# Reworked start-up of the conditional residual kernel: batches 0 and 1 ramped together, loads split over two queues, matmul terms regrouped

A Trainium2 kernel in raw Bass, reviewed for correctness before it was run.

## The reference

~~~python
import numpy as np
import jax
import jax.numpy as jnp
def _softmax(x, axis=-1):
    return jax.nn.softmax(x, axis=axis)
def _gelu(x):
    return jax.nn.gelu(x, approximate=True)
def _silu(x):
    return jax.nn.silu(x)
def _sigmoid(x):
    return jax.nn.sigmoid(x)
def _layernorm(x, axis=-1, eps=1e-05):
    m = jnp.mean(x, axis=axis, keepdims=True)
    v = jnp.var(x, axis=axis, keepdims=True)
    return (x - m) / jnp.sqrt(v + eps)
def _scatter_add(tgt, idx, src, axis=0):
    return tgt.at[idx].add(src)
def _segment_sum(src, seg, n):
    return jax.ops.segment_sum(src, seg, n)
kernel_name = 'mk_cond_resid_d2_seqx_r4_ebd33e'
def setup_inputs(seed: int=0):
    np.random.seed(seed)
    _w = jnp.asarray
    def _rec_inputs():
        import jax
        import jax.numpy as jnp
        _rk = jax.random.key(seed)
        x = 7.22e-05 + 1 * jax.random.normal(jax.random.fold_in(_rk, 1), (8, 512, 256), jnp.float32)
        _lenS = 512 - jax.random.randint(jax.random.fold_in(_rk, 7), (8,), 0, max(1, 512 // 4) + 1, jnp.int32)
        _lenS2 = 512 - jax.random.randint(jax.random.fold_in(_rk, 8), (8,), 0, max(1, 512 // 4) + 1, jnp.int32)
        cond_8 = jax.random.uniform(jax.random.fold_in(_rk, 11), (8, 8), jnp.float32, 0.0, 0.999837)
        return (x, cond_8)
    x, cond_8 = _rec_inputs()
    def _L0_cond_setup():
        import jax, jax.numpy as jnp
        import numpy as np
        key = jax.random.key(seed)
        k1, k2, k3, k4, k5 = jax.random.split(key, 5)
        B, N, T, O, G = (32, 64, 256, 256, 8)
        x = jax.random.normal(k1, (B, N, T), dtype=jnp.float32)
        y = jax.random.uniform(k2, (B, G), dtype=jnp.float32)
        weight = jax.random.normal(k3, (G, O, T), dtype=jnp.float32) * (1.0 / np.sqrt(T))
        mask = jax.random.uniform(k4, (O, T), dtype=jnp.float32)
        bias = jax.random.normal(k5, (O,), dtype=jnp.float32)
        return {'x': x, 'y': y, 'weight': weight, 'mask': mask, 'bias': bias}
    _L0_cond_all = _L0_cond_setup()
    _L0_cond_in = {k: v for k, v in _L0_cond_all.items() if k in ('weight', 'mask', 'bias')}
    del _L0_cond_all
    def _L1_cond_setup():
        import jax, jax.numpy as jnp
        import numpy as np
        R = 16
        ALPHA = 32.0
        SCALING = ALPHA / R
        key = jax.random.key(seed)
        ks = jax.random.split(key, 6)
        B, T, C, O, E = (16, 375, 256, 256, 8)
        x = jax.random.normal(ks[0], (B, T, C), dtype=jnp.float32)
        w = jax.random.uniform(ks[1], (B, E), dtype=jnp.float32)
        W_base = jax.random.normal(ks[2], (O, C), dtype=jnp.float32) * 0.02
        b_base = jax.random.normal(ks[3], (O,), dtype=jnp.float32) * 0.02
        As = jax.random.normal(ks[4], (E, R, C), dtype=jnp.float32) * 0.02
        Bs = jax.random.normal(ks[5], (E, O, R), dtype=jnp.float32) * 0.02
        return {'x': x, 'w': w, 'W_base': W_base, 'b_base': b_base, 'As': As, 'Bs': Bs}
    _L1_cond_all = _L1_cond_setup()
    _L1_cond_in = {k: v for k, v in _L1_cond_all.items() if k in ('W_base', 'b_base', 'As', 'Bs')}
    del _L1_cond_all
    return {'x': x, 'cond_8': cond_8, 'L0_cond_weight': _L0_cond_in['weight'], 'L0_cond_mask': _L0_cond_in['mask'], 'L0_cond_bias': _L0_cond_in['bias'], 'L1_cond_W_base': _L1_cond_in['W_base'], 'L1_cond_b_base': _L1_cond_in['b_base'], 'L1_cond_As': _L1_cond_in['As'], 'L1_cond_Bs': _L1_cond_in['Bs']}
def reference(x, cond_8, L0_cond_weight, L0_cond_mask, L0_cond_bias, L1_cond_W_base, L1_cond_b_base, L1_cond_As, L1_cond_Bs):
    import jax
    import jax.numpy as jnp
    def _L0_cond_ref(x, y, weight, mask, bias):
        import jax, jax.numpy as jnp
        import numpy as np
        masked_w = weight * mask[None, :, :]
        w_bot = jnp.einsum('bg,got->bot', y, masked_w)
        return jnp.einsum('bnt,bot->bno', x, w_bot) + bias
    def _L1_cond_ref(x, w, W_base, b_base, As, Bs):
        import jax, jax.numpy as jnp
        import numpy as np
        R = 16
        ALPHA = 32.0
        SCALING = ALPHA / R
        out = jnp.einsum('btc,oc->bto', x, W_base) + b_base
        h = jnp.einsum('btc,erc->bter', x, As)
        lora = jnp.einsum('bter,eor,be->bto', h, Bs, w)
        return out + lora * SCALING
    x = x + _L0_cond_ref(x, cond_8, L0_cond_weight, L0_cond_mask, L0_cond_bias)
    x = x + _L1_cond_ref(x, cond_8, L1_cond_W_base, L1_cond_b_base, L1_cond_As, L1_cond_Bs)
    return x
_drawn_inputs = setup_inputs
def setup_inputs(seed=0):
    import zlib
    import numpy as np
    out = dict(_drawn_inputs(seed))
    spreads = {}
    factors = {'L1_cond_b_base': 5.545}
    for name, (base, spread) in spreads.items():
        noise = np.random.default_rng([zlib.crc32(name.encode()), seed]).standard_normal(out[name].shape)
        drawn = base * np.exp(spread * noise) if base else spread * noise
        out[name] = jnp.asarray(drawn.astype(out[name].dtype))
    for name, factor in factors.items():
        out[name] = (out[name] * factor).astype(out[name].dtype)
    return out
~~~

## The kernel before

This version passed the check below.

~~~python
import concourse.bass as bass
from concourse import mybir
from contextlib import ExitStack
def conditional_residual_kernel(nc: bass.Bass, head: bass.AP, rest: bass.AP, packs: bass.AP, lora_in: bass.AP,
                                base: bass.AP, rows: bass.AP, xT: bass.AP, outT: bass.AP):
    f32 = mybir.dt.float32
    f32r = mybir.dt.float32r
    bf16 = mybir.dt.bfloat16
    ALU = mybir.AluOpType
    ACT = mybir.ActivationFunctionType
    P = 128
    NB, _, XW = xT.shape
    NT = 2
    TOK = XW // NT
    C = base.shape[1] // NT
    H = P
    NG = 8
    TB = P // NG
    KQ = 2
    TQ = KQ * TB
    NQ = C // TQ
    MIXW = P
    EXPW = KQ * C
    PACKW = EXPW + NT * TQ
    SCALING = 32.0 / 16
    EARLY = 6
    LEAD = 4
    XBUF = 4
    W1BUF = 4
    WARM = 24
    assert packs.shape == (NQ - 1, P, PACKW)
    OB0, OB1, OA, OBT = NB, NB + NT, NB + 2 * NT, NB + 2 * NT + C
    with ExitStack() as ctx:
        def sb(name, shape, dt=f32):
            return ctx.enter_context(nc.sbuf_tensor(name, shape, dt))
        def pb(name, shape):
            return ctx.enter_context(nc.psum_tensor(name, shape, f32))
        def sem(name):
            return ctx.enter_context(nc.semaphore(name))
        packs_sb = sb("packs_sb", [P, MIXW + NQ * PACKW])
        mix = packs_sb[:, 0:MIXW]
        def pack(q):
            at = MIXW + q * PACKW
            return (packs_sb[:, at:at + EXPW].rearrange("p (k c) -> p k c", k=KQ),
                    packs_sb[:, at + EXPW:at + PACKW].rearrange("p (j t) -> p j t", j=NT))
        lora_sb = sb("lora_sb", [P, OBT + C])
        cond_er = lora_sb[:, 0:NB]
        bias0 = lora_sb[:, OB0:OB0 + NT]
        bias1 = lora_sb[:, OB1:OB1 + NT]
        A_er = lora_sb[:, OA:OA + C]
        B_er = lora_sb[:, OBT:OBT + C]
        base_sb = sb("base_sb", [P, NT, C])
        rows_sb = sb("rows_sb", [P, NT + 1, C])
        base_rows = rows_sb[:, 0:NT, :]
        bias0_row = rows_sb[:, NT, :]
        x_sb = sb("x_sb", [P, NB, NT, TOK])
        warm = sb("warm", [P, 128], bf16)
        ident = sb("ident", [P, P])
        row_products = sb("row_products", [P, C])
        A_bias0 = sb("A_bias0", [P, 1])
        base_bias0 = sb("base_bias0", [P, NT])
        bias_sum = sb("bias_sum", [P, NT])
        fixed_bias = sb("fixed_bias", [P, NT])
        low_bias = sb("low_bias", [P, NB])
        bias_sb = sb("bias_sb", [P, NT, NB])
        B_hi = sb("B_hi", [P, C], f32r)
        B_lo = sb("B_lo", [P, C], f32r)
        A_hi = sb("A_hi", [P, NB, C], f32r)
        A_lo = sb("A_lo", [P, NB, C], f32r)
        W1 = sb("W1", [P, W1BUF, NT, C])
        W1_hi = sb("W1_hi", [P, W1BUF, NT, C], f32r)
        W1_lo = sb("W1_lo", [P, W1BUF, NT, C], f32r)
        W0 = sb("W0", [P, NB, NT, C])
        W0_hi = sb("W0_hi", [P, 2, NT, C], f32r)
        W0_lo = sb("W0_lo", [P, 2, NT, C], f32r)
        M_hi = sb("M_hi", [P, 2, NT, C], f32r)
        M_lo = sb("M_lo", [P, 2, NT, C], f32r)
        def diagonal(b):
            return W0[:, b].rearrange("p j (k c) -> p (j k) c", k=NT)[:, 0:2 * NT:NT + 1, :]
        x_hi = sb("x_hi", [P, XBUF, NT, TOK], f32r)
        x_lo = sb("x_lo", [P, XBUF, NT, TOK], f32r)
        out_sb = sb("out_sb", [P, 2, NT, TOK])
        ps_out = [pb(f"ps_out{i}", [P, TOK]) for i in range(2 * NT)]
        ps_merge = [pb(f"ps_merge{i}", [P, NT, C]) for i in range(2)]
        ps_lora = [pb(f"ps_lora{i}", [P, NT, C]) for i in range(2)]
        ps_mix = ps_out
        ps_last = ps_lora[0][:, 0, :]
        ps_bias = ps_lora[1][:, 0, 0:NT * NB].rearrange("p (j b) -> p j b", j=NT)
        mix_in, lora_arrived, base_in, rows_in = sem("mix_in"), sem("lora_arrived"), sem("base_in"), sem("rows_in")
        pack_in = [sem(f"pack_in{q}") for q in range(NQ)]
        x_in = [sem(f"x_in{b}") for b in range(NB)]
        warm_set, ident_zero, ident_done = sem("warm_set"), sem("ident_zero"), sem("ident_done")
        base_done, dots_done, low_done, fixed_done = sem("base_done"), sem("dots_done"), sem("low_done"), sem("fixed_done")
        bias_mm, bias_done, bhi_done, blo_done = sem("bias_mm"), sem("bias_done"), sem("bhi_done"), sem("blo_done")
        ahi_done, alo_done = sem("ahi_done"), sem("alo_done")
        lora_mm, w1_done, w1hi_done, w1lo_done = sem("lora_mm"), sem("w1_done"), sem("w1hi_done"), sem("w1lo_done")
        mix_mm, w0_done, w0hi_done, w0lo_done = sem("mix_mm"), sem("w0_done"), sem("w0hi_done"), sem("w0lo_done")
        w0hi_first, w0lo_first, w0lo_early = sem("w0hi_first"), sem("w0lo_first"), sem("w0lo_early")
        xlo_first = sem("xlo_first")
        eye_first, eye_early, eye_done = sem("eye_first"), sem("eye_early"), sem("eye_done")
        merge_mm, mhi_done, mlo_done = sem("merge_mm"), sem("mhi_done"), sem("mlo_done")
        xhi_done, xlo_done = sem("xhi_done"), sem("xlo_done")
        apply_mm = sem("apply_mm")
        out_done = [sem(f"out_done{j}") for j in range(NT)]
        last_done = sem("last_done")
        stored = [[sem(f"stored{i}{j}") for j in range(NT)] for i in range(2)]
        block = ctx.enter_context(nc.Block())
        @block.sync
        def _(sp):
            def load_pack(q):
                at = MIXW + q * PACKW
                sp.dma_start(packs_sb[:, at:at + PACKW], packs[q - 1]).then_inc(pack_in[q], 16)
            cut = MIXW + C
            sp.dma_start(packs_sb[:, 0:cut], head).then_inc(mix_in, 16)
            sp.dma_start(packs_sb[:, cut:MIXW + PACKW], rest).then_inc(pack_in[0], 16)
            sp.dma_start(lora_sb[:, :], lora_in).then_inc(lora_arrived, 16)
            load_pack(1)
            load_pack(2)
            sp.dma_start(base_sb[:, :, :], base.rearrange("p (j o) -> p j o", j=NT)).then_inc(base_in, 16)
            for q in range(3, NQ):
                load_pack(q)
            for b in range(NB):
                sp.dma_start(x_sb[:, b], xT[b].rearrange("p (j n) -> p j n", j=NT)).then_inc(x_in[b], 16)
                if b == 0:
                    sp.dma_start(rows_sb[:, :, :], rows.rearrange("p (j c) -> p j c", j=NT + 1)).then_inc(rows_in, 16)
            for b in range(NB):
                for j in range(NT):
                    if b < NB - 1 or j < NT - 1:
                        sp.wait_ge(out_done[j], b + 1)
                        sp.dma_start(outT[b, j], out_sb[:, b % 2, j, :]).then_inc(stored[b % 2][j], 16)
            sp.wait_ge(last_done, 1)
            sp.dma_start(outT[NB - 1, 1, :, 0:TOK // 2],
                         out_sb[:, 1, 1, 0:TOK // 2]).then_inc(stored[1][1], 16)
            sp.wait_ge(out_done[1], NB)
            sp.dma_start(outT[NB - 1, 1, :, TOK // 2:TOK],
                         out_sb[:, 1, 1, TOK // 2:TOK]).then_inc(stored[1][1], 16)
            for i in range(2):
                for j in range(NT):
                    sp.wait_ge(stored[i][j], 16 * (NB // 2 + (i == 1 and j == 1)))
        @block.gpsimd
        def _(pool):
            pool.memset(ident[:, :], 0.0).then_inc(ident_zero, 1)
            pool.wait_ge(ident_zero, 1)
            pool.affine_select(out=ident[:, :], in_=ident[:, :], compare_op=ALU.not_equal, fill=1.0,
                               base=0, pattern=[[-1, P]], channel_multiplier=1).then_inc(ident_done, 1)
            pool.wait_ge(ident_done, 1)
            pool.wait_ge(base_in, 16)
            for j in range(NT):
                diag = base_sb[:, j, j * P:(j + 1) * P]
                pool.tensor_tensor(diag, diag, ident[:, :], ALU.add).then_inc(base_done, 1)
            def w1_lo(b):
                pool.wait_ge(w1hi_done, b + 1)
                if b >= W1BUF:
                    pool.wait_ge(merge_mm, b - W1BUF + 1)
                pool.tensor_tensor(W1_lo[:, b % W1BUF], W1[:, b % W1BUF], W1_hi[:, b % W1BUF].bitcast(f32),
                                   ALU.subtract).then_inc(w1lo_done, 1)
            def w0_lo(b):
                pool.wait_ge(w0hi_done, b + 1)
                if b >= 2:
                    pool.wait_ge(merge_mm, b - 1)
                pool.tensor_tensor(W0_lo[:, b % 2], W0[:, b], W0_hi[:, b % 2].bitcast(f32),
                                   ALU.subtract).then_inc(w0lo_done, 1)
            def eye(b):
                pool.tensor_tensor(diagonal(b), diagonal(b), ident[:, :].unsqueeze(1).to_broadcast([P, NT, P]),
                                   ALU.add).then_inc(eye_done, 1)
            w1_lo(0)
            w1_lo(1)
            pool.wait_ge(w0_done, NQ // 2)
            pool.tensor_tensor(W0[:, 0, 0, 0:H], W0[:, 0, 0, 0:H], ident[:, :], ALU.add).then_inc(eye_first, 1)
            pool.wait_ge(w0hi_first, 1)
            pool.tensor_tensor(W0_lo[:, 0, :, 0:H], W0[:, 0, :, 0:H], W0_hi[:, 0, :, 0:H].bitcast(f32),
                               ALU.subtract).then_inc(w0lo_first, 1)
            pool.wait_ge(xhi_done, 1)
            pool.tensor_tensor(x_lo[:, 0], x_sb[:, 0], x_hi[:, 0].bitcast(f32), ALU.subtract).then_inc(xlo_first, 1)
            w1_lo(2)
            pool.wait_ge(w0_done, NQ)
            eye(2)
            eye(3)
            for b in range(NB):
                if b + 2 < NB:
                    w0_lo(b + 2)
                if b + 4 < NB:
                    eye(b + 4)
                if b + 3 < NB:
                    w1_lo(b + 3)
        @block.scalar
        def _(act):
            def a_hi(b):
                nc.scalar.activation(A_hi[:, b], A_er, ACT.Copy,
                                     scale=cond_er[:, b:b + 1]).then_inc(ahi_done, 1)
            def w1_hi(b):
                act.wait_ge(w1_done, b + 1)
                if b >= W1BUF:
                    act.wait_ge(merge_mm, b - W1BUF + 1)
                nc.scalar.activation(W1_hi[:, b % W1BUF], W1[:, b % W1BUF], ACT.Copy).then_inc(w1hi_done, 1)
            def w0_hi(b):
                if b == 1:
                    act.wait_ge(eye_early, 2)
                if b >= 2:
                    act.wait_ge(eye_done, b - 1)
                    act.wait_ge(merge_mm, b - 1)
                nc.scalar.activation(W0_hi[:, b % 2], W0[:, b], ACT.Copy).then_inc(w0hi_done, 1)
            def m_hi(b):
                act.wait_ge(merge_mm, b + 1)
                if b >= 2:
                    act.wait_ge(apply_mm, 2 * (b - 1))
                nc.scalar.activation(M_hi[:, b % 2], ps_merge[b % 2][:, :, :], ACT.Copy).then_inc(mhi_done, 1)
            def split_x_hi(b):
                act.wait_ge(x_in[b], 16)
                if b >= XBUF:
                    act.wait_ge(apply_mm, 2 * (b - XBUF + 1))
                nc.scalar.activation(x_hi[:, b % XBUF], x_sb[:, b], ACT.Copy).then_inc(xhi_done, 1)
            def out0(b):
                act.wait_ge(apply_mm, 2 * b + 1)
                if b == 0:
                    act.wait_ge(bias_done, 1)
                if b >= 2:
                    act.wait_ge(stored[b % 2][0], 16 * (b // 2))
                nc.scalar.activation(out_sb[:, b % 2, 0, :], ps_out[b % 2 * NT][:, :], ACT.Identity,
                                     bias=bias_sb[:, 0, b:b + 1]).then_inc(out_done[0], 1)
            act.wait_ge(lora_arrived, 16)
            a_hi(0)
            nc.scalar.activation(B_hi[:, :], B_er, ACT.Copy, scale=SCALING).then_inc(bhi_done, 1)
            for b in range(1, EARLY):
                a_hi(b)
            w1_hi(0)
            w1_hi(1)
            act.wait_ge(eye_first, 1)
            nc.scalar.activation(W0_hi[:, 0, :, 0:H], W0[:, 0, :, 0:H], ACT.Copy).then_inc(w0hi_first, 1)
            split_x_hi(0)
            w1_hi(2)
            act.wait_ge(eye_early, 1)
            nc.scalar.activation(W0_hi[:, 0, :, H:C], W0[:, 0, :, H:C], ACT.Copy).then_inc(w0hi_done, 1)
            w0_hi(1)
            m_hi(0)
            w0_hi(2)
            split_x_hi(1)
            for b in range(NB):
                if b + 1 < NB:
                    m_hi(b + 1)
                if EARLY <= b + 5 < NB:
                    a_hi(b + 5)
                if b == 0:
                    w1_hi(3)
                if b + 2 < NB:
                    split_x_hi(b + 2)
                out0(b)
                if 4 <= b + 3 < NB:
                    w1_hi(b + 3)
                if b + 3 < NB:
                    w0_hi(b + 3)
            b = NB - 1
            act.wait_ge(apply_mm, 2 * b + 2)
            act.wait_ge(stored[b % 2][1], 16 * (b // 2))
            nc.scalar.activation(out_sb[:, b % 2, 1, 0:TOK // 2], ps_out[b % 2 * NT + 1][:, 0:TOK // 2], ACT.Identity,
                                 bias=bias_sb[:, 1, b:b + 1]).then_inc(last_done, 1)
        @block.vector
        def _(dve):
            nc.vector.memset(warm[:, :], 0.0).then_inc(warm_set, 1)
            def a_lo(b):
                dve.wait_ge(ahi_done, b + 1)
                nc.vector.scalar_tensor_tensor(out=A_lo[:, b], in0=A_er, scalar=cond_er[:, b:b + 1],
                                               in1=A_hi[:, b].bitcast(f32),
                                               op0=ALU.mult, op1=ALU.subtract).then_inc(alo_done, 1)
            def w1(b):
                dve.wait_ge(lora_mm, b + 1)
                if b >= W1BUF:
                    dve.wait_ge(w1lo_done, b - W1BUF + 1)
                nc.vector.tensor_tensor(W1[:, b % W1BUF], ps_lora[b % 2][:, :, :], base_sb[:, :, :],
                                        ALU.add).then_inc(w1_done, 1)
            def w0(q):
                dve.wait_ge(mix_mm, q + 1)
                dve.wait_ge(pack_in[q], 16)
                ts = slice(q * TQ, (q + 1) * TQ)
                nc.vector.tensor_tensor(
                    W0[:, :, :, ts].rearrange("p b j t -> p j b t"),
                    ps_mix[q % 4][:, :].rearrange("p (j b t) -> p j b t", j=NT, t=TQ),
                    pack(q)[1].unsqueeze(2).to_broadcast([P, NT, NB, TQ]),
                    ALU.mult).then_inc(w0_done, 1)
            def split_x_lo(b):
                dve.wait_ge(xhi_done, b + 1)
                if b >= XBUF:
                    dve.wait_ge(apply_mm, 2 * (b - XBUF + 1))
                nc.vector.tensor_tensor(x_lo[:, b % XBUF], x_sb[:, b], x_hi[:, b % XBUF].bitcast(f32),
                                        ALU.subtract).then_inc(xlo_done, 1)
            def m_lo(b):
                dve.wait_ge(mhi_done, b + 1)
                if b >= 2:
                    dve.wait_ge(apply_mm, 2 * (b - 1))
                nc.vector.tensor_tensor(M_lo[:, b % 2], ps_merge[b % 2][:, :, :], M_hi[:, b % 2].bitcast(f32),
                                        ALU.subtract).then_inc(mlo_done, 1)
            def out1(b):
                dve.wait_ge(apply_mm, 2 * b + 2)
                if b >= 2:
                    dve.wait_ge(stored[b % 2][1], 16 * (b // 2))
                nc.vector.tensor_scalar(out_sb[:, b % 2, 1, :], ps_out[b % 2 * NT + 1][:, :],
                                        bias_sb[:, 1, b:b + 1], None, ALU.add).then_inc(out_done[1], 1)
            def dot(row, out):
                return nc.vector.tensor_tensor_reduce(out=row_products[:, :], in0=row, in1=bias0_row, scale=1.0,
                                                      scalar=0.0, op0=ALU.mult, op1=ALU.add, accum_out=out)
            dve.wait_ge(lora_arrived, 16)
            a_lo(0)
            dve.wait_ge(bhi_done, 1)
            nc.vector.scalar_tensor_tensor(out=B_lo[:, :], in0=B_er, scalar=SCALING, in1=B_hi[:, :].bitcast(f32),
                                           op0=ALU.mult, op1=ALU.subtract).then_inc(blo_done, 1)
            a_lo(1)
            w0(0)
            a_lo(2)
            w0(1)
            dve.wait_ge(base_done, NT)
            w1(0)
            a_lo(3)
            w0(2)
            w1(1)
            w0(3)
            w0(4)
            a_lo(4)
            w1(2)
            w0(5)
            w0(6)
            w0(7)
            dve.wait_ge(w0_done, NQ)
            nc.vector.tensor_tensor(W0[:, 0, 1, H:C], W0[:, 0, 1, H:C], ident[:, :], ALU.add).then_inc(eye_early, 1)
            nc.vector.tensor_tensor(diagonal(1), diagonal(1), ident[:, :].unsqueeze(1).to_broadcast([P, NT, P]),
                                    ALU.add).then_inc(eye_early, 1)
            dve.wait_ge(w0hi_done, 1)
            nc.vector.tensor_tensor(W0_lo[:, 0, :, H:C], W0[:, 0, :, H:C], W0_hi[:, 0, :, H:C].bitcast(f32),
                                    ALU.subtract).then_inc(w0lo_early, 1)
            dve.wait_ge(w0hi_done, 2)
            nc.vector.tensor_tensor(W0_lo[:, 1], W0[:, 1], W0_hi[:, 1].bitcast(f32), ALU.subtract).then_inc(w0lo_early, 1)
            w1(3)
            m_lo(0)
            dve.wait_ge(rows_in, 16)
            dot(A_er, A_bias0[:, :]).then_inc(dots_done, 1)
            dve.wait_ge(dots_done, 1)
            nc.vector.tensor_scalar(low_bias[:, :], cond_er, A_bias0[:, :], SCALING,
                                    ALU.mult, ALU.mult).then_inc(low_done, 1)
            m_lo(1)
            split_x_lo(1)
            for j in range(NT):
                dve.wait_ge(dots_done, 1 + j)
                dot(base_rows[:, j, :], base_bias0[:, j:j + 1]).then_inc(dots_done, 1)
            nc.vector.tensor_tensor(bias_sum[:, :], bias0, bias1, ALU.add).then_inc(fixed_done, 1)
            dve.wait_ge(fixed_done, 1)
            dve.wait_ge(dots_done, 1 + NT)
            nc.vector.tensor_tensor(fixed_bias[:, :], bias_sum[:, :], base_bias0[:, :], ALU.add).then_inc(fixed_done, 1)
            dve.wait_ge(fixed_done, 2)
            dve.wait_ge(bias_mm, 1)
            for j in range(NT):
                last = nc.vector.tensor_scalar(bias_sb[:, j, :], ps_bias[:, j, :], fixed_bias[:, j:j + 1], None, ALU.add)
            last.then_inc(bias_done, 1)
            dve.wait_ge(bias_done, 1)
            for b in range(1, NB):
                out1(b - 1)
                if b + 4 < NB:
                    a_lo(b + 4)
                if b + 3 < NB:
                    w1(b + 3)
                if b + 1 < NB:
                    split_x_lo(b + 1)
                    m_lo(b + 1)
            b = NB - 1
            dve.wait_ge(apply_mm, 2 * b + 3)
            dve.wait_ge(stored[b % 2][1], 16 * (b // 2))
            nc.vector.tensor_scalar(out_sb[:, b % 2, 1, TOK // 2:TOK], ps_last,
                                    bias_sb[:, 1, b:b + 1], None, ALU.add).then_inc(out_done[1], 1)
        @block.tensor
        def _(pe):
            def product(out, terms, lo_ready=None):
                for n, (hi_l, _, hi_r, lo_r) in enumerate(terms):
                    nc.tensor.matmul(out, hi_l, hi_r, start=(n == 0), stop=False)
                    nc.tensor.matmul(out, hi_l, lo_r, start=False, stop=False)
                if lo_ready is not None:
                    pe.wait_ge(*lo_ready)
                for n, (_, lo_l, hi_r, _) in enumerate(terms):
                    mm = nc.tensor.matmul(out, lo_l, hi_r, start=False, stop=(n == len(terms) - 1))
                return mm
            def lora(b):
                pe.wait_ge(ahi_done, b + 1)
                if b == 0:
                    pe.wait_ge(blo_done, 1)
                if b >= 2:
                    pe.wait_ge(w1_done, b - 1)
                if b == 5:
                    pe.wait_ge(bias_done, 1)
                for j in range(NT):
                    cols = slice(j * P, (j + 1) * P)
                    mm = product(ps_lora[b % 2][:, j, :],
                                 [(A_hi[:, b, cols], A_lo[:, b, cols], B_hi[:, :], B_lo[:, :])],
                                 lo_ready=(alo_done, b + 1))
                mm.then_inc(lora_mm, 1)
            def mixed(q):
                if q == 0:
                    pe.wait_ge(mix_in, 16)
                else:
                    pe.wait_ge(pack_in[q], 16)
                if q >= 4:
                    pe.wait_ge(w0_done, q - 3)
                dst = ps_mix[q % 4][:, :].rearrange("p (j b k t) -> p j b k t", j=NT, k=KQ, t=TB)
                for k in range(KQ):
                    if q == 0 and k == 1:
                        pe.wait_ge(pack_in[0], 16)
                    for j in range(NT):
                        mm = nc.tensor.matmul(dst[:, j, :, k, :], pack(q)[0][:, k, j * P:(j + 1) * P], mix,
                                              start=True, stop=True)
                mm.then_inc(mix_mm, 1)
            def merge_half(b, i, lo_ready):
                rows = slice(i * P, (i + 1) * P)
                return product(ps_merge[b % 2][:, i, :],
                               [(W0_hi[:, b % 2, j, rows], W0_lo[:, b % 2, j, rows],
                                 W1_hi[:, b % W1BUF, j], W1_lo[:, b % W1BUF, j]) for j in range(NT)], lo_ready)
            def merge(b):
                pe.wait_ge(w0hi_done, b + 1)
                pe.wait_ge(w1lo_done, b + 1)
                if b >= 2:
                    pe.wait_ge(mlo_done, b - 1)
                for i in range(NT):
                    mm = merge_half(b, i, (w0lo_early, 2) if b == 1 else (w0lo_done, b - 1))
                mm.then_inc(merge_mm, 1)
            def apply(b):
                pe.wait_ge(mhi_done, b + 1)
                if b == 0:
                    pe.wait_ge(xlo_first, 1)
                else:
                    pe.wait_ge(xlo_done, b)
                m_lo_ready = (mlo_done, b + 1)
                for i in range(NT):
                    if b >= 2:
                        pe.wait_ge(out_done[i], b - 1)
                    cols = slice(i * P, (i + 1) * P)
                    whole = b < NB - 1 or i < NT - 1
                    for n in [slice(0, TOK)] if whole else [slice(0, TOK // 2), slice(TOK // 2, TOK)]:
                        bank = ps_out[b % 2 * NT + i][:, n] if n.start == 0 else ps_last
                        product(bank, [(M_hi[:, b % 2, j, cols], M_lo[:, b % 2, j, cols],
                                        x_hi[:, b % XBUF, j, n], x_lo[:, b % XBUF, j, n]) for j in range(NT)],
                                m_lo_ready).then_inc(apply_mm, 1)
            pe.wait_ge(warm_set, 1)
            for _ in range(WARM):
                nc.tensor.matmul(ps_merge[0][:, 0, 0:P], warm[:, :], warm[:, :], start=True, stop=True)
            mixed(0)
            mixed(1)
            lora(0)
            mixed(2)
            lora(1)
            mixed(3)
            mixed(4)
            lora(2)
            mixed(5)
            mixed(6)
            mixed(7)
            pe.wait_ge(w0hi_first, 1)
            pe.wait_ge(w1lo_done, 1)
            merge_half(0, 0, (w0lo_first, 1))
            lora(3)
            lora(4)
            pe.wait_ge(w0hi_done, 1)
            merge_half(0, 1, (w0lo_early, 1)).then_inc(merge_mm, 1)
            merge(1)
            pe.wait_ge(w0_done, NQ)
            apply(0)
            pe.wait_ge(w1_done, 4)
            pe.wait_ge(low_done, 1)
            for i in range(NT):
                mm = nc.tensor.matmul(ps_bias[:, i, :], B_er[:, i * P:(i + 1) * P], low_bias[:, :],
                                      start=True, stop=True)
            mm.then_inc(bias_mm, 1)
            for b in range(1, NB):
                if b + 1 < NB:
                    merge(b + 1)
                apply(b)
                if b + LEAD < NB:
                    lora(b + LEAD)
def kernel(x, cond_8, L0_cond_weight, L0_cond_mask, L0_cond_bias,
           L1_cond_W_base, L1_cond_b_base, L1_cond_As, L1_cond_Bs):
    import numpy as np
    import concourse.bacc as bacc
    from concourse.bass_utils import run_bass_kernel_spmd
    P = 128
    x, cond, weight, mask, bias0, base, bias1, As, Bs = (
        np.asarray(a) for a in (x, cond_8, L0_cond_weight, L0_cond_mask, L0_cond_bias,
                                L1_cond_W_base, L1_cond_b_base, L1_cond_As, L1_cond_Bs))
    NB, TOK, C = x.shape
    G = weight.shape[0]
    NT = C // P
    TB = P // G
    R = As.shape[1]
    def halves(a):
        return np.ascontiguousarray(a.reshape(NT, P, -1).transpose(1, 0, 2).reshape(P, -1))
    KQ = 2
    TQ = KQ * TB
    NQ = C // TQ
    mix = np.zeros((G, TB, NB, TB), cond.dtype)
    for t in range(TB):
        mix[:, t, :, t] = cond.T
    experts = weight.reshape(G, C, NQ, KQ, TB).transpose(0, 4, 2, 3, 1).reshape(P, NQ, KQ * C)
    masks = mask.reshape(NT, P, NQ, TQ).transpose(1, 2, 0, 3).reshape(P, NQ, NT * TQ)
    packs = np.concatenate([mix.reshape(P, P), np.concatenate([experts, masks], axis=2).reshape(P, -1)], axis=1)
    A_er = As.reshape(G * R, C)
    lora = np.concatenate([np.repeat(cond.T, R, axis=0), halves(bias0[:, None]), halves(bias1[:, None]),
                           A_er, Bs.transpose(0, 2, 1).reshape(G * R, C)], axis=1)
    rows = np.concatenate([halves(base), np.broadcast_to(bias0, (P, C))], axis=1)
    xT = np.ascontiguousarray(x.transpose(0, 2, 1).reshape(NB, NT, P, TOK).transpose(0, 2, 1, 3).reshape(NB, P, NT * TOK))
    cut = P + C
    first = P + packs.shape[1] // NQ - P // NQ
    arrays = {"head": packs[:, :cut], "rest": packs[:, cut:first],
              "packs": packs[:, first:].reshape(P, NQ - 1, -1).transpose(1, 0, 2), "lora": lora, "base": halves(base.T), "rows": rows, "xT": xT}
    arrays = {n: np.ascontiguousarray(a) for n, a in arrays.items()}
    nc = bacc.Bacc("TRN2", target_bir_lowering=False, num_devices=1)
    f32 = mybir.dt.float32
    args = [nc.dram_tensor(f"{n}_dram", a.shape, f32, kind="ExternalInput").ap() for n, a in arrays.items()]
    outT = nc.dram_tensor("outT_dram", (NB, NT, P, TOK), f32, kind="ExternalOutput").ap()
    conditional_residual_kernel(nc, *args, outT)
    r = run_bass_kernel_spmd(nc, [{f"{n}_dram": a for n, a in arrays.items()}], core_ids=[0])
    got = np.asarray(r.results[0]["outT_dram"])
    return np.ascontiguousarray(got.reshape(NB, C, TOK).transpose(0, 2, 1))
~~~

## The change

The change shortens the ramp before the steady loop. The first halves of the merged layer-0 weights for batches 0 and 1 are prepared in one step, the second halves follow, and `ramp_hi` and `ramp_lo` replace the one-off semaphores that served batch 0. The LoRA and base loads move to the Activation queue so that the packs stream without a break on SP. The low part of x for batch 0 moves to the Vector engine, `lora` and `w1` run earlier, and `product` issues all hi·hi terms before the hi·lo terms.

~~~diff
--- before.py
+++ after.py
@@ -26,9 +26,9 @@
     EARLY = 6
     LEAD = 4
     XBUF = 4
     W1BUF = 4
-    WARM = 24
+    WARM = 21
     assert packs.shape == (NQ - 1, P, PACKW)
     OB0, OB1, OA, OBT = NB, NB + NT, NB + 2 * NT, NB + 2 * NT + C
     with ExitStack() as ctx:
         def sb(name, shape, dt=f32):
@@ -94,11 +94,10 @@
         bias_mm, bias_done, bhi_done, blo_done = sem("bias_mm"), sem("bias_done"), sem("bhi_done"), sem("blo_done")
         ahi_done, alo_done = sem("ahi_done"), sem("alo_done")
         lora_mm, w1_done, w1hi_done, w1lo_done = sem("lora_mm"), sem("w1_done"), sem("w1hi_done"), sem("w1lo_done")
         mix_mm, w0_done, w0hi_done, w0lo_done = sem("mix_mm"), sem("w0_done"), sem("w0hi_done"), sem("w0lo_done")
-        w0hi_first, w0lo_first, w0lo_early = sem("w0hi_first"), sem("w0lo_first"), sem("w0lo_early")
-        xlo_first = sem("xlo_first")
-        eye_first, eye_early, eye_done = sem("eye_first"), sem("eye_early"), sem("eye_done")
+        ramp_hi, ramp_lo = sem("ramp_hi"), sem("ramp_lo")
+        eye_first, eye_second, eye_done = sem("eye_first"), sem("eye_second"), sem("eye_done")
         merge_mm, mhi_done, mlo_done = sem("merge_mm"), sem("mhi_done"), sem("mlo_done")
         xhi_done, xlo_done = sem("xhi_done"), sem("xlo_done")
         apply_mm = sem("apply_mm")
         out_done = [sem(f"out_done{j}") for j in range(NT)]
@@ -112,13 +111,9 @@
                 sp.dma_start(packs_sb[:, at:at + PACKW], packs[q - 1]).then_inc(pack_in[q], 16)
             cut = MIXW + C
             sp.dma_start(packs_sb[:, 0:cut], head).then_inc(mix_in, 16)
             sp.dma_start(packs_sb[:, cut:MIXW + PACKW], rest).then_inc(pack_in[0], 16)
-            sp.dma_start(lora_sb[:, :], lora_in).then_inc(lora_arrived, 16)
-            load_pack(1)
-            load_pack(2)
-            sp.dma_start(base_sb[:, :, :], base.rearrange("p (j o) -> p j o", j=NT)).then_inc(base_in, 16)
-            for q in range(3, NQ):
+            for q in range(1, NQ):
                 load_pack(q)
             for b in range(NB):
                 sp.dma_start(x_sb[:, b], xT[b].rearrange("p (j n) -> p j n", j=NT)).then_inc(x_in[b], 16)
                 if b == 0:
@@ -154,27 +149,23 @@
                     pool.wait_ge(merge_mm, b - W1BUF + 1)
                 pool.tensor_tensor(W1_lo[:, b % W1BUF], W1[:, b % W1BUF], W1_hi[:, b % W1BUF].bitcast(f32),
                                    ALU.subtract).then_inc(w1lo_done, 1)
             def w0_lo(b):
-                pool.wait_ge(w0hi_done, b + 1)
-                if b >= 2:
-                    pool.wait_ge(merge_mm, b - 1)
+                pool.wait_ge(w0hi_done, b - 1)
+                pool.wait_ge(merge_mm, b - 1)
                 pool.tensor_tensor(W0_lo[:, b % 2], W0[:, b], W0_hi[:, b % 2].bitcast(f32),
                                    ALU.subtract).then_inc(w0lo_done, 1)
             def eye(b):
                 pool.tensor_tensor(diagonal(b), diagonal(b), ident[:, :].unsqueeze(1).to_broadcast([P, NT, P]),
                                    ALU.add).then_inc(eye_done, 1)
             w1_lo(0)
+            pool.wait_ge(w0_done, NQ // 2)
+            pool.tensor_tensor(W0[:, 0:2, 0, 0:H], W0[:, 0:2, 0, 0:H], ident[:, :].unsqueeze(1).to_broadcast([P, 2, P]),
+                               ALU.add).then_inc(eye_first, 1)
             w1_lo(1)
-            pool.wait_ge(w0_done, NQ // 2)
-            pool.tensor_tensor(W0[:, 0, 0, 0:H], W0[:, 0, 0, 0:H], ident[:, :], ALU.add).then_inc(eye_first, 1)
-            pool.wait_ge(w0hi_first, 1)
-            pool.tensor_tensor(W0_lo[:, 0, :, 0:H], W0[:, 0, :, 0:H], W0_hi[:, 0, :, 0:H].bitcast(f32),
-                               ALU.subtract).then_inc(w0lo_first, 1)
-            pool.wait_ge(xhi_done, 1)
-            pool.tensor_tensor(x_lo[:, 0], x_sb[:, 0], x_hi[:, 0].bitcast(f32), ALU.subtract).then_inc(xlo_first, 1)
             w1_lo(2)
             pool.wait_ge(w0_done, NQ)
+            pool.wait_ge(xlo_done, 1)
             eye(2)
             eye(3)
             for b in range(NB):
                 if b + 2 < NB:
@@ -193,13 +184,10 @@
                 if b >= W1BUF:
                     act.wait_ge(merge_mm, b - W1BUF + 1)
                 nc.scalar.activation(W1_hi[:, b % W1BUF], W1[:, b % W1BUF], ACT.Copy).then_inc(w1hi_done, 1)
             def w0_hi(b):
-                if b == 1:
-                    act.wait_ge(eye_early, 2)
-                if b >= 2:
-                    act.wait_ge(eye_done, b - 1)
-                    act.wait_ge(merge_mm, b - 1)
+                act.wait_ge(eye_done, b - 1)
+                act.wait_ge(merge_mm, b - 1)
                 nc.scalar.activation(W0_hi[:, b % 2], W0[:, b], ACT.Copy).then_inc(w0hi_done, 1)
             def m_hi(b):
                 act.wait_ge(merge_mm, b + 1)
                 if b >= 2:
@@ -217,32 +205,33 @@
                 if b >= 2:
                     act.wait_ge(stored[b % 2][0], 16 * (b // 2))
                 nc.scalar.activation(out_sb[:, b % 2, 0, :], ps_out[b % 2 * NT][:, :], ACT.Identity,
                                      bias=bias_sb[:, 0, b:b + 1]).then_inc(out_done[0], 1)
+            act.dma_start(lora_sb[:, :], lora_in).then_inc(lora_arrived, 16)
+            act.dma_start(base_sb[:, :, :], base.rearrange("p (j o) -> p j o", j=NT)).then_inc(base_in, 16)
             act.wait_ge(lora_arrived, 16)
             a_hi(0)
             nc.scalar.activation(B_hi[:, :], B_er, ACT.Copy, scale=SCALING).then_inc(bhi_done, 1)
             for b in range(1, EARLY):
                 a_hi(b)
             w1_hi(0)
             w1_hi(1)
             act.wait_ge(eye_first, 1)
-            nc.scalar.activation(W0_hi[:, 0, :, 0:H], W0[:, 0, :, 0:H], ACT.Copy).then_inc(w0hi_first, 1)
+            nc.scalar.activation(W0_hi[:, 0:2, :, 0:H], W0[:, 0:2, :, 0:H], ACT.Copy).then_inc(ramp_hi, 1)
+            w1_hi(2)
             split_x_hi(0)
-            w1_hi(2)
-            act.wait_ge(eye_early, 1)
-            nc.scalar.activation(W0_hi[:, 0, :, H:C], W0[:, 0, :, H:C], ACT.Copy).then_inc(w0hi_done, 1)
-            w0_hi(1)
+            for b in range(2):
+                act.wait_ge(eye_second, 1)
+                nc.scalar.activation(W0_hi[:, b, :, H:C], W0[:, b, :, H:C], ACT.Copy).then_inc(ramp_hi, 1)
+            w1_hi(3)
             m_hi(0)
+            split_x_hi(1)
             w0_hi(2)
-            split_x_hi(1)
             for b in range(NB):
                 if b + 1 < NB:
                     m_hi(b + 1)
                 if EARLY <= b + 5 < NB:
                     a_hi(b + 5)
-                if b == 0:
-                    w1_hi(3)
                 if b + 2 < NB:
                     split_x_hi(b + 2)
                 out0(b)
                 if 4 <= b + 3 < NB:
@@ -297,39 +286,42 @@
                                         bias_sb[:, 1, b:b + 1], None, ALU.add).then_inc(out_done[1], 1)
             def dot(row, out):
                 return nc.vector.tensor_tensor_reduce(out=row_products[:, :], in0=row, in1=bias0_row, scale=1.0,
                                                       scalar=0.0, op0=ALU.mult, op1=ALU.add, accum_out=out)
+            def ramp_low(b, ready):
+                dve.wait_ge(ramp_hi, ready)
+                half = slice(0, H) if ready == 1 else slice(H, C)
+                nc.vector.tensor_tensor(W0_lo[:, b, :, half], W0[:, b, :, half], W0_hi[:, b, :, half].bitcast(f32),
+                                        ALU.subtract).then_inc(ramp_lo, 1)
             dve.wait_ge(lora_arrived, 16)
             a_lo(0)
             dve.wait_ge(bhi_done, 1)
             nc.vector.scalar_tensor_tensor(out=B_lo[:, :], in0=B_er, scalar=SCALING, in1=B_hi[:, :].bitcast(f32),
                                            op0=ALU.mult, op1=ALU.subtract).then_inc(blo_done, 1)
             a_lo(1)
             w0(0)
             a_lo(2)
-            w0(1)
             dve.wait_ge(base_done, NT)
             w1(0)
+            w0(1)
+            w1(1)
             a_lo(3)
             w0(2)
-            w1(1)
+            w1(2)
             w0(3)
+            a_lo(4)
             w0(4)
-            a_lo(4)
-            w1(2)
+            ramp_low(slice(0, 2), 1)
+            w1(3)
             w0(5)
             w0(6)
             w0(7)
             dve.wait_ge(w0_done, NQ)
-            nc.vector.tensor_tensor(W0[:, 0, 1, H:C], W0[:, 0, 1, H:C], ident[:, :], ALU.add).then_inc(eye_early, 1)
-            nc.vector.tensor_tensor(diagonal(1), diagonal(1), ident[:, :].unsqueeze(1).to_broadcast([P, NT, P]),
-                                    ALU.add).then_inc(eye_early, 1)
-            dve.wait_ge(w0hi_done, 1)
-            nc.vector.tensor_tensor(W0_lo[:, 0, :, H:C], W0[:, 0, :, H:C], W0_hi[:, 0, :, H:C].bitcast(f32),
-                                    ALU.subtract).then_inc(w0lo_early, 1)
-            dve.wait_ge(w0hi_done, 2)
-            nc.vector.tensor_tensor(W0_lo[:, 1], W0[:, 1], W0_hi[:, 1].bitcast(f32), ALU.subtract).then_inc(w0lo_early, 1)
-            w1(3)
+            nc.vector.tensor_tensor(W0[:, 0:2, 1, H:C], W0[:, 0:2, 1, H:C], ident[:, :].unsqueeze(1).to_broadcast([P, 2, P]),
+                                    ALU.add).then_inc(eye_second, 1)
+            ramp_low(0, 2)
+            ramp_low(1, 3)
+            split_x_lo(0)
             m_lo(0)
             dve.wait_ge(rows_in, 16)
             dot(A_er, A_bias0[:, :]).then_inc(dots_done, 1)
             dve.wait_ge(dots_done, 1)
@@ -366,10 +358,11 @@
                                     bias_sb[:, 1, b:b + 1], None, ALU.add).then_inc(out_done[1], 1)
         @block.tensor
         def _(pe):
             def product(out, terms, lo_ready=None):
-                for n, (hi_l, _, hi_r, lo_r) in enumerate(terms):
+                for n, (hi_l, _, hi_r, _) in enumerate(terms):
                     nc.tensor.matmul(out, hi_l, hi_r, start=(n == 0), stop=False)
+                for hi_l, _, _, lo_r in terms:
                     nc.tensor.matmul(out, hi_l, lo_r, start=False, stop=False)
                 if lo_ready is not None:
                     pe.wait_ge(*lo_ready)
                 for n, (_, lo_l, hi_r, _) in enumerate(terms):
@@ -409,21 +402,17 @@
                 return product(ps_merge[b % 2][:, i, :],
                                [(W0_hi[:, b % 2, j, rows], W0_lo[:, b % 2, j, rows],
                                  W1_hi[:, b % W1BUF, j], W1_lo[:, b % W1BUF, j]) for j in range(NT)], lo_ready)
             def merge(b):
-                pe.wait_ge(w0hi_done, b + 1)
+                pe.wait_ge(w0hi_done, b - 1)
                 pe.wait_ge(w1lo_done, b + 1)
-                if b >= 2:
-                    pe.wait_ge(mlo_done, b - 1)
+                pe.wait_ge(mlo_done, b - 1)
                 for i in range(NT):
-                    mm = merge_half(b, i, (w0lo_early, 2) if b == 1 else (w0lo_done, b - 1))
+                    mm = merge_half(b, i, (w0lo_done, b - 1))
                 mm.then_inc(merge_mm, 1)
             def apply(b):
                 pe.wait_ge(mhi_done, b + 1)
-                if b == 0:
-                    pe.wait_ge(xlo_first, 1)
-                else:
-                    pe.wait_ge(xlo_done, b)
+                pe.wait_ge(xlo_done, b + 1)
                 m_lo_ready = (mlo_done, b + 1)
                 for i in range(NT):
                     if b >= 2:
                         pe.wait_ge(out_done[i], b - 1)
@@ -437,26 +426,27 @@
             pe.wait_ge(warm_set, 1)
             for _ in range(WARM):
                 nc.tensor.matmul(ps_merge[0][:, 0, 0:P], warm[:, :], warm[:, :], start=True, stop=True)
             mixed(0)
+            lora(0)
             mixed(1)
-            lora(0)
+            lora(1)
             mixed(2)
-            lora(1)
+            lora(2)
             mixed(3)
             mixed(4)
-            lora(2)
+            lora(3)
             mixed(5)
             mixed(6)
             mixed(7)
-            pe.wait_ge(w0hi_first, 1)
-            pe.wait_ge(w1lo_done, 1)
-            merge_half(0, 0, (w0lo_first, 1))
-            lora(3)
+            for b in range(2):
+                pe.wait_ge(ramp_hi, 1)
+                pe.wait_ge(w1lo_done, b + 1)
+                merge_half(b, 0, (ramp_lo, 1))
             lora(4)
-            pe.wait_ge(w0hi_done, 1)
-            merge_half(0, 1, (w0lo_early, 1)).then_inc(merge_mm, 1)
-            merge(1)
+            for b in range(2):
+                pe.wait_ge(ramp_hi, 2 + b)
+                merge_half(b, 1, (ramp_lo, 2 + b)).then_inc(merge_mm, 1)
             pe.wait_ge(w0_done, NQ)
             apply(0)
             pe.wait_ge(w1_done, 4)
             pe.wait_ge(low_done, 1)
~~~

## The check

The check is the build for the chip, then a run in the instruction-level simulator with its race detector on. The run must end, and the outputs must be finite and agree with the reference within bounds. The ways it can end:

A. it passes
B. a data race: two accesses to the same memory (SBUF, PSUM or DRAM) that nothing orders, a PSUM bank conflict among them
C. a semaphore race: a wait that different increments can meet, or an increment or clear that is not ordered with a wait and can change what the wait sees
D. deadlock or hang: instructions wait on each other for ever, whether the build finds the cycle, the simulator stops, or the run times out
E. NaN or inf turns up in an output or on the way
F. wrong values: finite, but they differ from the reference by more than the check allows
G. a read of memory that was never written or still holds another tile's data, or an access out of bounds
H. the build refuses the kernel: no space, an operand or instruction that the hardware rules do not allow, or a check of the builder such as low-precision accumulation
I. the chip stops the program with an error

## The review, before the run

**W0 for b = 0, 1.** The Vector engine writes it in `w0(q)`, 32 t-columns per trip, so `pool.wait_ge(w0_done, NQ // 2)` covers columns 0:128. Pool then adds the identity to `W0[:, 0:2, 0, 0:H]`. ACT waits for `eye_first` and reads `W0[:, 0:2, :, 0:H]`. `w0(4)` may run at the same time, but it writes columns 128:160, which are disjoint. The old code already overlapped strided accesses this way. The second diagonal block `W0[:, 0:2, 1, H:C]` is added after `dve.wait_ge(w0_done, NQ)`, and ACT waits for `eye_second`. Batches 2..7 get `eye(2)`, `eye(3)`, then `eye(b + 4)`, so each batch gets both blocks exactly once.

**ramp_hi / ramp_lo.** ACT alone raises `ramp_hi`: 1 (both first halves), 2 (b=0 second), 3 (b=1 second). The Vector engine alone raises `ramp_lo`: 1, 2, 3. PE waits 1/1 for `merge_half(b, 0)` and `2 + b` for `merge_half(b, 1)`. The values match and each semaphore has one producer. All of `W0_hi` and `W0_lo` is written before it is read.

**Vector engine read-after-write.** `ramp_low` at 1 reads what `w0(0..3)` wrote. The order runs `w0_done` → Pool → `eye_first` → ACT → `ramp_hi` → Vector. At 2 and 3 it runs through `eye_second`. `ident` reaches the Vector engine through `base_done`.

**Reuse of W0_hi / W0_lo.** `w0_hi(2)` and `w0_lo(2)` wait for `merge_mm` ≥ 1, which follows PE's wait on `ramp_lo` ≥ 2, so the reads and writes of `ramp_low` on slot 0 are over. Slot 1 uses `merge_mm` ≥ 2, after `ramp_lo` ≥ 3.

**Shifted counts.** `w0hi_done` now starts with b=2, so it is b−1 after `w0_hi(b)`. `merge` and `w0_lo` both wait for b−1. `w0lo_done` keeps b−1. `xlo_done` now counts b=0, and `apply` waits for b+1. `w0_hi`, `w0_lo` and `merge` are not called with b < 2. Each of `w1`, `w1_hi`, `w1_lo`, `lora`, `split_x_hi` and `split_x_lo` runs once for each b in 0..7.

**PSUM.** The four halves go to `ps_merge[0]`, `[1]`, `[0]`, `[1]`. Each accumulation group closes before the next `start=True` in its bank, so clearing the bank's bits loses no open sum. `merge_mm` = 1 comes after both halves of bank 0, and `m_hi(0)` reads bank 0 while PE writes bank 1. `lora(2)`, `lora(3)`, `lora(4)` wait for `w1_done` ≥ 1, 2, 3, the last reader of their bank. `ps_bias` still waits for `w1_done` ≥ 4, and `lora(5)` for `bias_done`. `apply(0)` takes `ps_out` after `w0_done` = 8.

**Deadlock.** This area deserves the least trust.
- Vector `w1(0)`, `w1(1)`, `w1(2)` need `lora(0..2)`, which need only `a_lo(0..2)`, `blo_done` and `w1_done` ≥ 1; all come earlier in Vector order.
- `ramp_low(…, 1)` needs ACT past `w1_hi(1)` and Pool past `w1_lo(0)` and `w0(3)`; all are earlier.
- `w1(3)` needs `lora(3)`, which PE issues before `mixed(5)` with `alo_done` ≥ 4 and `w1_done` ≥ 2, both met.
- `merge_half(1, 0)` needs `w1_lo(1)`, which is not behind anything late.
- Pool's `wait_ge(xlo_done, 1)` needs `split_x_lo(0)`. That stands before `m_lo(0)` and needs only `split_x_hi(0)` and `ramp_hi` = 3.
- ACT's `m_hi(0)` follows `w1_hi(3)`, whose `w1(3)` is already done; `w0_hi(2)` needs `eye(2)`. No cycle is found.

**Loads.** `lora_sb` and `base_sb` have their own semaphores, and every consumer waits on them directly or through `base_done`, `ahi_done` or `low_done`. A plain DMA from ACT is legal.

**Shapes and numerics.** The new operands have at most three free dimensions, as `w0` already had. The broadcast has the form that `eye` used. Regrouping `product` changes only the order of fp32 accumulation. `WARM` has no effect on data.

Chances: A 93%, B 2%, C 1%, D 2%, E 0.3%, F 0.7%, G 0.3%, H 0.5%, I 0.2%.

Forecast: A

## The result

The version passed the check. It also gave the right result on a Trainium2 chip.

## Why

The check passed. No run with a wait left out is shown, so the slips below come from reading and are marked not run.

**One increment for two batches.** Pool adds the identity to `W0[:, 0:2, 0, 0:H]` after `pool.wait_ge(w0_done, NQ // 2)`. Four `w0` trips of 32 columns make 128, which is exactly `0:H`. ACT then converts `W0[:, 0:2, :, 0:H]` in one instruction and raises `ramp_hi` to 1. PE may therefore wait for 1 in both trips of `merge_half(b, 0)`. The second halves are two instructions, so `ramp_hi` reaches 2 for b=0 and 3 for b=1, and `pe.wait_ge(ramp_hi, 2 + b)` matches. `ramp_lo` goes through the same values. A wait of 2 for both second halves would let PE read `W0_hi[:, 1, :, H:C]` before it is written (not run).

**Vector stops in the middle of the `w0` trips.** In Vector order `ramp_low(slice(0, 2), 1)` stands after `w0(4)` and before `w0(5)`. It waits for `ramp_hi` = 1, which ACT raises after `eye_first`, which Pool raises after `w0_done` ≥ 4. Vector has already issued five trips, so the chain ends. Had Pool waited for `NQ` there, the count would stop at 5: `w0(5)` stands behind `ramp_low`, and the engines would wait in a ring (not run).

**PE's mixed products under the new Vector order.** `mixed(4)` to `mixed(7)` wait for `w0_done` ≥ 1 to 4. All four counts come from trips ahead of `ramp_low`, so PE can reach the first merge halves. `lora(3)` stands between `mixed(4)` and `mixed(5)` and needs `w1_done` ≥ 2 and `alo_done` ≥ 4. `w1(1)` and `a_lo(3)` both stand before `w0(2)` in Vector order.

**Pool's wait for `xlo_done`.** `pool.wait_ge(xlo_done, 1)` stands before `eye(2)`. `split_x_lo(0)` stands before `m_lo(0)` on Vector and needs `split_x_hi(0)` and the ramp, neither of which needs `eye(2)`. Placed after `m_lo(1)`, it would close a ring. `m_lo(1)` needs `m_hi(1)`, which stands after `w0_hi(2)` on ACT. That waits for `eye_done`, and Pool would not have raised it (not run).

**Slots used again.** `w0_hi(2)` overwrites slot 0 after `merge_mm` ≥ 1. PE reaches that count only past `ramp_lo` ≥ 2, so Vector has finished reading the slot too. Slot 1 uses `merge_mm` ≥ 2 and `ramp_lo` ≥ 3. Because the ramp no longer raises `w0hi_done`, batch 2 is its first count. `w0_lo` and `merge` both moved to `b - 1`. Leaving `b + 1` in `merge` would stop PE at `merge(2)`: it would wait for the third increment, that of `w0_hi(4)`, which itself waits for `merge_mm` ≥ 3, the increment of `merge(2)` (not run).

**PSUM groups.** A `ps_merge` tensor is 2 × 256 fp32, one whole 2 KiB bank, and both halves of a batch live in it. The Trainium skill's page "PSUM — Partial Sum Buffer" says that the first matmul of a group clears the written-bits over the whole bank in the quadrants it writes, here all four. The PE order is half 0 of bank 0, half 0 of bank 1, `lora(4)`, then the second halves, and each call of `product` closes its group first. The regrouped `product` still sets `start` only at n = 0 of its first loop. Interleaving two halves of one bank term by term would lose a partial sum (not run).

**Loads.** `lora_arrived` and `base_in` each keep one DMA and one count of 16, so moving the issue to ACT changes no wait.

The evidence does not show which waits are strictly needed, nor whether the ramp became faster.

## On a chip

This version also gave the right result on a Trainium2 chip, as the result states. A simulator pass alone leaves engine and DMA timing open: the Trainium skill's "VectorE: DVE Perf Modes" measures stale reads between consecutive Vector instructions with no semaphore, and here semaphores on other engines stand between the new W0 writes and `ramp_low`. A right chip result does not by itself show that every timing is safe.

## The review in hindsight

The forecast was right. The deciding step was following each new count to its single producer: "`ramp_hi`: 1 (both first halves), 2 (b=0 second), 3 (b=1 second)", together with the shifted `w0hi_done` and `xlo_done`. The slot-reuse paragraph also carried weight, because it tied `merge_mm` back to `ramp_lo` and so covered Vector's reads as well as PE's.

The deadlock paragraph was thinner than it looked. It says of `lora(3)` that "PE issues before `mixed(5)`" but does not say that it stands behind `mixed(4)`. Nowhere does it check the `w0_done` waits of `mixed(4)` to `mixed(7)` against the new Vector order, in which `ramp_low(slice(0, 2), 1)` interrupts the `w0` trips. The line `pe.wait_ge(w0_done, q - 3)` closes it: the largest count needed is 4, and five trips stand ahead of the interruption.

## What to carry to other kernels

When some trips of a loop get their own semaphores, recount the old semaphore from its new first increment and recompute every wait on it, on every engine. When one instruction serves two batches, check that both consumers wait for at least the count its single increment reaches. When a wait is placed in the middle of a producer's trips, count how many trips stand ahead of it and compare that with every wait on the way back to it.
